# A change to a kernel

A Trainium2 kernel in raw Bass. Each change is traced through the code before it is run; then its result is given, and at the end why.

## The inputs

From the reference program:

~~~python
kernel_name = 'mk_prb_d1_jaxref_r2_07ff84'
_drawn_inputs = setup_inputs
def setup_inputs(seed: int=0):
    np.random.seed(seed)
    _w = jnp.asarray
    def _L0_attn_setup():
        import jax, jax.numpy as jnp
        import numpy as np
        N_HEAD = 16
        Q_DIM = 64
        V_DIM = 64
        WINDOW = 129
        DIL = 1
        key = jax.random.key(seed)
        ks = jax.random.split(key, 9)
        B, N, E = (1, 1024, 512)
        s = 0.02
        return {'x': jax.random.normal(ks[0], (B, N, E), jnp.float32), 'Wq': jax.random.normal(ks[1], (E, N_HEAD * Q_DIM), jnp.float32) * s, 'bq': jax.random.normal(ks[2], (N_HEAD * Q_DIM,), jnp.float32) * s, 'Wk': jax.random.normal(ks[3], (E, N_HEAD * Q_DIM), jnp.float32) * s, 'bk': jax.random.normal(ks[4], (N_HEAD * Q_DIM,), jnp.float32) * s, 'Wv': jax.random.normal(ks[5], (E, N_HEAD * V_DIM), jnp.float32) * s, 'bv': jax.random.normal(ks[6], (N_HEAD * V_DIM,), jnp.float32) * s, 'Wo': jax.random.normal(ks[7], (N_HEAD * V_DIM, E), jnp.float32) * s, 'bo': jax.random.normal(ks[8], (E,), jnp.float32) * s}
    _L0_attn_in = _L0_attn_setup()
    def _L0_ffn_setup():
        import jax, jax.numpy as jnp
        import numpy as np
        D_MODEL = 512
        M = 64
        INNER = 16
        key = jax.random.key(seed)
        ks = jax.random.split(key, 9)
        def init(k, shape, fan_in):
            bound = 1.0 / np.sqrt(fan_in)
            return jax.random.uniform(k, shape, jnp.float32, -bound, bound)
        x = jax.random.normal(ks[0], (16, 2048, D_MODEL), dtype=jnp.float32)
        Win = init(ks[1], (D_MODEL, M), D_MODEL)
        bin_ = init(ks[2], (M,), D_MODEL)
        W1 = init(ks[3], (M, INNER), 1)
        b1 = init(ks[4], (M, INNER), 1)
        W2 = init(ks[5], (M, INNER), INNER)
        b2 = init(ks[6], (M,), INNER)
        Wout = init(ks[7], (M, D_MODEL), M)
        bout = init(ks[8], (D_MODEL,), M)
        return {'x': x, 'Win': Win, 'bin_': bin_, 'W1': W1, 'b1': b1, 'W2': W2, 'b2': b2, 'Wout': Wout, 'bout': bout}
    _L0_ffn_in = _L0_ffn_setup()
    _d = {'L0_attn_x': _L0_attn_in['x'], 'L0_attn_Wq': _L0_attn_in['Wq'], 'L0_attn_bq': _L0_attn_in['bq'], 'L0_attn_Wk': _L0_attn_in['Wk'], 'L0_attn_bk': _L0_attn_in['bk'], 'L0_attn_Wv': _L0_attn_in['Wv'], 'L0_attn_bv': _L0_attn_in['bv'], 'L0_attn_Wo': _L0_attn_in['Wo'], 'L0_attn_bo': _L0_attn_in['bo'], 'L0_ffn_Win': _L0_ffn_in['Win'], 'L0_ffn_bin_': _L0_ffn_in['bin_'], 'L0_ffn_W1': _L0_ffn_in['W1'], 'L0_ffn_b1': _L0_ffn_in['b1'], 'L0_ffn_W2': _L0_ffn_in['W2'], 'L0_ffn_b2': _L0_ffn_in['b2'], 'L0_ffn_Wout': _L0_ffn_in['Wout'], 'L0_ffn_bout': _L0_ffn_in['bout']}
    _x0 = _d['L0_attn_x']
    _d['L0_attn_x'] = jax.random.normal(jax.random.fold_in(jax.random.key(seed), 1), (8, 1024, 512), dtype=_x0.dtype)
    del _x0
    return _d
def setup_inputs(seed=0):
    import zlib
    import numpy as np
    out = dict(_drawn_inputs(seed))
    spreads = {}
    factors = {'L0_attn_bq': 25.596,
     'L0_attn_bk': 41.617,
     'L0_attn_bv': 4.228,
     'L0_attn_bo': 3.025,
     'L0_ffn_bin_': 8.0}
    for name, (base, spread) in spreads.items():
        noise = np.random.default_rng([zlib.crc32(name.encode()), seed]).standard_normal(out[name].shape)
        drawn = base * np.exp(spread * noise) if base else spread * noise
        out[name] = jnp.asarray(drawn.astype(out[name].dtype))
    for name, factor in factors.items():
        out[name] = (out[name] * factor).astype(out[name].dtype)
    return out
~~~

## The kernel

This version passes the check below. Parts that the changes do not touch are left out, as marked.

~~~python
from contextlib import ExitStack
import concourse.bass as bass
from concourse import mybir
F32 = mybir.dt.float32
F32R = mybir.dt.float32r
F16 = mybir.dt.float16
AXIS_X = mybir.AxisListType.X
ALU = mybir.AluOpType
ACT = mybir.ActivationFunctionType
P = 128
def band_attention_ffn(nc, x, Wq, bq, Wk, bk, Wv, bv, Wo, bo, Win, bin_, W1, b1, W2, b2, Wout, bout, out):
    B, N, E = x.shape
    HD = Wq.shape[1]
    D = 64
    PAIRS = HD // P
    M, INNER = W1.shape
    T = N // P
# ... lines 18 to 20 left out
    LINE = N // 2
    EPS = 1e-5
    X_SCALE, W_TOP, V_SCALE, P_SCALE = 2.0 ** 11, 2.0 ** 15, 2.0 ** -17, 2.0 ** 15
    BIAS_TOP, W_FLOOR = 2.0 ** 5, 2.0 ** -36
    ONE_BIT = 2.0 ** 23 + 1.0
    assert (E, N, HD, M, B) == (4 * P, 8 * P, 1024, 64, 8) and HALF + P <= WIN
    with ExitStack() as ctx:
        def sb(name, shape, dt=F32):
            return ctx.enter_context(nc.sbuf_tensor(name, shape, dt))
        def bank(name):
            return ctx.enter_context(nc.psum_tensor(name, [P, 512], F32))
        def sem(name):
            return ctx.enter_context(nc.semaphore(name))
        acc = sb("acc", [P, 2, T, E])
        xn = sb("xn", [P, T, E])
        ffn = xn[:].rearrange("p t e -> p (t e)")
# ... lines 37 to 39 left out
        ffn_g_parts = [sb(f"ffn_g_{part}", [P, LINE], F32R) for part in ("hi", "lo")]
        xT = [sb(f"xT_{part}", [P, KC, N], F16) for part in ("hi", "lo")]
# ... lines 42 to 44 left out
        wo_raw = sb("wo_raw", [P, E])
        wo_split = sb("wo_split", [P, 2, E], F16)
# ... lines 47 to 55 stand in the diff
        v = sb("v", [P, T, 2, 2, D], F16)
        probs = sb("probs", [P, 2, T, WIN])
        pT = [[sb(f"pT{i}_{part}", [P, 2 * LINE], F16) for part in ("hi", "lo")] for i in range(2)]
        o_part = [sb(f"o_part{i}", [P, LINE]) for i in range(2)]
        o_sum = [sb(f"o_sum{i}", [P, LINE]) for i in range(2)]
        oT = [sb(f"oT_{part}", [P, N], F16) for part in ("hi", "lo")]
        mask = sb("mask", [P, WIN])
        ident = sb("ident", [P, P])
        bias_row = sb("bias_row", [P, E])
        bias_2 = sb("bias_2", [P, E])
# ... lines 66 to 78 stand in the diff
        wout_raw = sb("wout_raw", [P, E])
        wout = [sb(f"wout_{part}", [P, E], F32R) for part in ("hi", "lo")]
# ... lines 81 to 91 left out
        ps = [bank(f"ps{i}") for i in range(8)]
# ... lines 93 to 99 left out
        FIRST_XT_BANK = (7, 2, 0, 4)
# ... lines 101 to 106 stand in the diff
        x_quarter = [sem(f"x_quarter_{i}") for i in range(4)]
# ... lines 108 to 119 left out
        wo_hi, wo_lo = sem("wo_hi"), sem("wo_lo")
# ... lines 121 to 124 left out
        scored, masked, max_ready = sem("scored"), sem("masked"), sem("max_ready")
# ... lines 126 to 140 stand in the diff
        pv_done, o_half, o_summed, oT_hi, oT_lo = (sem(s) for s in ("pv_done", "o_half", "o_summed", "oT_hi", "oT_lo"))
# ... lines 142 to 146 left out
        hi, lo = 0, 1
        PASSES = [(hi, hi), (hi, lo), (lo, hi)]
        V_, Q_, K_ = 0, 1, 2
# ... lines 150 to 154 left out
        def f32(a):
# ... lines 156 to 163 stand in the diff
            return range(4 * half, 4 * half + 4)
# ... lines 165 to 184 left out
        def _(sp):
# ... lines 186 to 209 left out
            def load_x(b, half):
                if b - 1 > 0:
# ... lines 212 to 237 stand in the diff
# ... lines 238 to 241 left out
            for i in range(4):
                sp.dma_start(acc[:, 0, 2 * i:2 * i + 2], x_d[0][:, 2 * i:2 * i + 2]).then_inc(x_quarter[i], 16)
                if i == 1:
                    load_raw(V_, 0)
# ... lines 246 to 264 stand in the diff
            def step(n, b, k, proj=True, attend=True, out_proj=True, split=False, split_next=False, last=False):
                next_pair = (k + 1) % PAIRS
                loads_next = proj and not (last and k == PAIRS - 1)
                writes = k == 1 and out_proj
                if split:
                    if k in (2, 3):
                        load_x(b + 1, k - 2)
                    for i in (V_, Q_, K_):
# ... lines 273 to 282 stand in the diff
                            load_kept(n, i, 0)
                    if attend:
# ... lines 285 to 292 stand in the diff
                    load_x(b + 1, 1)
                if loads_next:
                    load_kept(n, V_, next_pair)
# ... lines 296 to 315 left out
# ... lines 316 to 321 stand in the diff
            def inverse_deviation(tiles, done):
                pool.wait_ge(ln_eps, done)
                pool.tensor_tensor(rstd[:, tiles], var_eps[:, tiles], minus_half[:, tiles], ALU.pow).then_inc(ln_rstd, 1)
            def split_low(n, i):
                pool.wait_ge(w_hi, 3 * n + i + 1)
                pool.tensor_scalar(w_raw[:, i], w_raw[:, i], w_scale[:, n, i:i + 1], None, ALU.mult).then_inc(w_raised, 1)
                pool.wait_ge(w_raised, 3 * n + i + 1)
                pool.tensor_tensor(w[lo][:, i], w_raw[:, i], w[hi][:, i], ALU.subtract).then_inc(w_lo, 1)
            def inverse_root(cols, ready, count, done):
                pool.wait_ge(ready, count)
                pool.tensor_tensor(top_inv[:, cols], top_used[:, cols], minus_half[:, cols], ALU.pow).then_inc(done, 1)
# ... lines 333 to 351 left out
            def step(n, b, k, proj=True, attend=True, split=False, split_next=False, last=False, **_):
                j = n - 1
                def normalise_weights(half):
                    pool.wait_ge(norm_ready, 2 * j + half + 1)
                    for h in range(2):
                        for t in tiles_of(half):
                            c = column(t // 2, h, t % 2)
                            pool.tensor_scalar(probs[:, h, t], probs[:, h, t], inv_l[:, c:c + 1], neg_e[:, c:c + 1],
                                               ALU.mult, ALU.add).then_inc(normed, 1)
                def output_low(half):
                    cols = slice(half * LINE, half * LINE + LINE)
                    pool.wait_ge(oT_hi, 2 * j + half + 1)
                    pool.tensor_tensor(oT[lo][:, cols], o_sum[half][:], oT[hi][:, cols], ALU.subtract) \
                        .then_inc(oT_lo, 1)
                def add_biases(p):
                    wait_for_rows(pool, b, 1)
# ... lines 368 to 383 stand in the diff
# ... lines 384 to 391 left out
                if k == 5 and not last:
                    inverse_deviation(slice(0, T), b + 3)
                if k == 1 and proj and b > 0:
                    add_biases(3)
                if attend:
# ... lines 397 to 403 stand in the diff
                    split_low(n + 1, K_)
            run_steps(pool, step)
        @block.scalar
        def _(act):
# ... lines 408 to 420 stand in the diff
                if n > 0:
                    used, count = ((v_proj, 2 * n), (qk_proj, 4 * n - 1), (qk_proj, 4 * n))[i]
                    act.wait_ge(used, count)
                    act.wait_ge(w_got[i], 16 * n)
                act.activation(w[hi][:, i], w_raw[:, i], ACT.Identity, scale=w_scale[:, n, i:i + 1]).then_inc(w_hi, 1)
            def normalise(b, t):
# ... lines 427 to 429 left out
                act.activation(xn[:, t], acc[:, b % 2, t], ACT.Identity, bias=shift[:, t:t + 1],
                               scale=rstd[:, t:t + 1]).then_inc(xn_ready, 1)
            def x_high(b, i):
                half, c = i // KC, i % KC
                act.wait_ge(xT_done, T * b + i + 1)
                act.activation(xT[hi][:, c, half * LINE:half * LINE + LINE], ps[xT_bank(b, i)][:], ACT.Copy) \
                    .then_inc(xT_hi, 1)
# ... lines 437 to 447 stand in the diff
# ... lines 448 to 450 left out
            act.activation(squares[:, 4, 0:KC * M], win_raw[:].rearrange("p k m -> p (k m)"), ACT.Square,
                           accum_out=top[:, 4:5]).then_inc(w_top[4], 1)
# ... lines 453 to 460 left out
            def step(n, b, k, proj=True, attend=True, split=False, split_next=False, last=False, **_):
# ... lines 462 to 531 left out
                def values_high(i):
                    act.wait_ge(v_T, 2 * n + i + 1)
                    act.activation(v[:, 4 * i:4 * i + 4, :, hi, :].rearrange("p c h d -> p (c h) d"),
                                   ps[VT_BANK[i]][:].rearrange("p (c d) -> p c d", d=D), ACT.Copy).then_inc(v_hi, 1)
                ffn = proj
                ln_next = proj and not last
                if ffn and k == 2:
# ... lines 539 to 552 stand in the diff
# ... lines 553 to 562 left out
                if attend:
# ... lines 564 to 570 stand in the diff
# ... lines 571 to 604 left out
                if ffn and k == 0:
                    gather(1)
                if attend:
                    weights_high(1, 1)
                if split_next:
                    split_high(n + 1, V_)
                if ffn and k == 0:
                    relu(0)
# ... lines 613 to 631 left out
                if ffn and k == 1:
                    relu(5)
                if attend:
                    weights_high(3, 1)
                if split_next:
                    split_high(n + 1, Q_)
                if ffn and k == 5:
                    relu(15)
# ... lines 640 to 648 left out
                if attend:
# ... lines 650 to 655 stand in the diff
# ... lines 656 to 670 left out
# ... lines 671 to 682 stand in the diff
        @block.vector
        def _(dve):
            for part in (hi, lo):
# ... lines 686 to 693 left out
            def mean_and_variance(tiles, seen, done):
# ... lines 695 to 698 left out
                cols = slice(tiles[0], tiles[-1] + 1)
# ... lines 700 to 702 left out
            def shift_rows(cols, done):
                dve.wait_ge(ln_rstd, done)
                dve.scalar_tensor_tensor(shift[:, cols], mean_var[:, cols, 0], -1.0, rstd[:, cols],
                                         ALU.mult, ALU.mult).then_inc(ln_shift, 1)
# ... lines 707 to 710 left out
            def x_low(b, i):
                half, c = i // KC, i % KC
                cols = slice(half * LINE, half * LINE + LINE)
# ... lines 714 to 799 stand in the diff
            dve.tensor_scalar(win[:, :, hi], win_raw[:], win_scale[:], None, ALU.mult).then_inc(dve_set, 1)
            dve.tensor_scalar(win_unit[:, 0:1], win_scale[:], X_SCALE, None, ALU.mult).then_inc(win_unit_ready, 1)
            dve.wait_ge(dve_set, 5)
            dve.scalar_tensor_tensor(win[:, :, lo], win_raw[:], win_scale[:], win[:, :, hi],
                                     ALU.mult, ALU.subtract).then_inc(win_ready, 1)
            dve.wait_ge(win_unit_ready, 1)
            dve.reciprocal(win_unit[:, 1:2], win_unit[:, 0:1]).then_inc(win_unit_ready, 1)
            def split_network_out():
                dve.wait_ge(const_in, 16 * N_CONST)
                dve.tensor_copy(wout[hi][:], wout_raw[:]).then_inc(dve_set, 1)
                dve.wait_ge(dve_set, 6)
                dve.tensor_tensor(wout[lo][:], wout_raw[:], f32(wout[hi][:]), ALU.subtract).then_inc(wout_ready, 1)
            def step(n, b, k, proj=True, attend=True, out_proj=True, split_next=False, last=False, **_):
# ... lines 813 to 935 left out
                if ln_next and k == 3:
# ... lines 937 to 944 stand in the diff
# ... lines 945 to 947 left out
                if out_proj:
                    add_output(1)
                if ffn and k == 2:
# ... lines 951 to 958 stand in the diff
# ... lines 959 to 962 left out
                if proj:
# ... lines 964 to 973 stand in the diff
# ... lines 974 to 977 left out
                if out_proj:
# ... lines 979 to 987 stand in the diff
# ... lines 988 to 1015 left out
                if ln_next and k == 3:
                    statistics(b + 1, 4)
                if proj:
                    centre_values()
                if ffn and k == 4:
                    hidden(13)
                if attend:
# ... lines 1023 to 1063 left out
                if proj:
# ... lines 1065 to 1069 left out
                    dve.tensor_tensor(v_back[:], v_new[:], bias_scaled[:, V_, k:k + 1], ALU.add) \
                        .then_inc(v_back_ready, 1)
                if ln_next and k == 5:
                    shift_rows(slice(0, T), b + 3)
                if ffn and k == 0 and b == 0:
                    split_network_out()
            run_steps(dve, step)
        @block.tensor
        def _(pe):
            def transpose_tile(b, i, t):
                c = i % KC
                return pe.transpose(ps[xT_bank(b, i)][:, t % 4 * P:t % 4 * P + P], xn[:, t, c * P:c * P + P], ident[:])
            def transpose_x(b, i):
                wait_for_rows(pe, b, i // KC)
# ... lines 1084 to 1098 stand in the diff
                def scores(tp):
# ... lines 1100 to 1180 left out
                def masks_read(tp):
                    pe.wait_ge(masked, 16 * j + 4 * tp + 4)
# ... lines 1183 to 1188 left out
                if proj:
# ... lines 1190 to 1192 left out
                        pe.wait_ge(qk_lo, 4 * (n - 1) + 2)
# ... lines 1194 to 1203 stand in the diff
                    else:
# ... lines 1205 to 1213 left out
                if attend:
# ... lines 1215 to 1218 left out
                        pe.wait_ge(o_summed, 4 * (j - 1) + 3)
# ... lines 1220 to 1226 stand in the diff
                if proj and k == 0:
                    pe.wait_ge(v_in, 2 * n + 1)
                    transpose_x(b, 5)
# ... lines 1230 to 1235 stand in the diff
# ... lines 1236 to 1265 left out
                if proj:
                    if out_proj:
                        outputs_added(0)
                    elif k == 0:
                        pe.wait_ge(xT_lo, T * b + 6)
# ... lines 1271 to 1276 stand in the diff
# ... lines 1277 to 1279 left out
                if out_proj:
# ... lines 1281 to 1287 left out
                if out_proj:
                    if not attend:
                        pe.wait_ge(o_summed, 4 * (n - 2) + 4)
                    elif k == 0 and proj:
# ... lines 1292 to 1297 stand in the diff
# ... lines 1298 to 1361 left out
                if attend:
# ... lines 1363 to 1378 left out
                    if out_proj:
                        outputs_added(6)
                    transpose_weights(3, 0)
                    if out_proj:
# ... lines 1383 to 1388 stand in the diff
# ... lines 1389 to 1391 left out
                if out_proj:
                    if attend:
                        weights_split(2, 0)
                    project_out(7)
                if attend:
                    weigh_values(3)
                if proj:
                    pe.wait_ge(v_centered, n + 1)
                    if n == 0:
# ... lines 1401 to 1415 left out
                    else:
                        weights_split(3, 0)
                    transpose_values(1)
            run_steps(pe, step)
_INS = ["L0_attn_x", "L0_attn_Wq", "L0_attn_bq", "L0_attn_Wk", "L0_attn_bk", "L0_attn_Wv", "L0_attn_bv", "L0_attn_Wo",
        "L0_attn_bo", "L0_ffn_Win", "L0_ffn_bin_", "L0_ffn_W1", "L0_ffn_b1", "L0_ffn_W2", "L0_ffn_b2", "L0_ffn_Wout",
# ... lines 1422 to 1436 left out
~~~

## The check

Each version is built for the chip and then run in the instruction-level simulator with its race detector on. The run must end, and the outputs must be finite and agree with the reference within bounds. A version can fail by a data race, a semaphore race, a deadlock, NaN or inf, wrong values, a read of memory that it has not written, or a refusal by the build. The simulator fills memory that was never written with NaN and refuses most reads of bytes that still belong to an earlier tile.

## Change 1, to the kernel above

~~~diff
--- before.py
+++ after.py
@@ -47,9 +47,6 @@
         wo = [wo_split[:, part] for part in range(2)]
         w_kept = nc.dram_tensor("w_kept", [PAIRS, P, 3, 2, KC, P], F16, kind="Internal").ap()
         wo_kept = nc.dram_tensor("wo_kept", [PAIRS, P, 2, E], F16, kind="Internal").ap()
-        top_kept = nc.dram_tensor("top_kept", [5, P], F32, kind="Internal").ap()
-        tops_kept = nc.dram_tensor("tops_kept", [P, 3], F32, kind="Internal").ap()
-        bias_kept = nc.dram_tensor("bias_kept", [3 * PAIRS], F32, kind="Internal").ap()
         qT = [sb(f"qT_{part}", [P, N], F32R) for part in ("hi", "lo")]
         kT = [sb(f"kT_{part}", [P, N + 2 * HALF], F32R) for part in ("hi", "lo")]
         vT = sb("vT", [P, N])
@@ -66,13 +63,12 @@
         bias_rows = sb("bias_rows", [3 * PAIRS, P])
         bias_qkv = sb("bias_qkv", [P, 3, PAIRS, 1])
         bias_scaled = sb("bias_scaled", [P, 3, PAIRS])
-        top, top_all, top_of = sb("top", [P, 5]), sb("top_all", [P, 5, P]), sb("top_of", [P, 5])
-        top_used, top_inv, top_dif = sb("top_used", [P, 5]), sb("top_inv", [P, 5]), sb("top_dif", [P, 5])
-        w_scale, win_scale, win_unit = sb("w_scale", [P, PAIRS, 4]), sb("win_scale", [P, 1]), sb("win_unit", [P, 2])
+        top, top_used, top_inv, top_dif = sb("top", [P, 5]), sb("top_used", [P, 5]), sb("top_inv", [P, 5]), sb("top_dif", [P, 5])
+        w_scale, win_scale, win_unit = sb("w_scale", [P, PAIRS + 2, 4]), sb("win_scale", [P, 1]), sb("win_unit", [P, 2])
         unit_s, unit_o = sb("unit_s", [P, PAIRS]), sb("unit_o", [P, PAIRS])
         unit_part = sb("unit_part", [P, 2])
-        bias_top, bias_all = sb("bias_top", [3 * PAIRS, 1]), sb("bias_all", [P, 3, PAIRS])
-        bias_floor = sb("bias_floor", [P, 3, PAIRS])
+        bias_squared = sb("bias_squared", [P, 3, PAIRS])
+        ones = sb("ones", [P, P])
         squares = sb("squares", [P, 5, E], F16)
         win_raw = sb("win_raw", [P, KC, M])
         win = sb("win", [P, KC, 2, M], F16)
@@ -101,6 +97,7 @@
         FFN_IN_BANK = (7, 3)
         FFN_OUT_BANK = ((0, 7), (1, 7), (2, 0), (7, 0))
         BIAS_BANK = 1
+        TOP_BANK, FIRST_TOP_BANK, TOP_COLUMN = 3, (1, 3, 6), 32
         WARM_UP = 28
         bias_rows_in, win_in, const_in = sem("bias_rows_in"), sem("win_in"), sem("const_in")
         bias_T, bias_in = sem("bias_T"), sem("bias_in")
@@ -126,15 +123,10 @@
         exp_done, l_ready, inv_ready, norm_ready = sem("exp_done"), sem("l_ready"), sem("inv_ready"), sem("norm_ready")
         l_scaled = sem("l_scaled")
         w_top = [sem(f"w_top_{s}") for s in ("v", "q", "k", "o", "win")]
-        top_sent, top_in, o_top_sent, o_top_in = sem("top_sent"), sem("top_in"), sem("o_top_sent"), sem("o_top_in")
-        win_top_sent, win_top_in = sem("win_top_sent"), sem("win_top_in")
-        bias_top_set, bias_top_sent, bias_top_in = sem("bias_top_set"), sem("bias_top_sent"), sem("bias_top_in")
-        floor_squared, floor_set = sem("floor_squared"), sem("floor_set")
-        top_summed, top_ready, root_ready, top_split = sem("top_summed"), sem("top_ready"), sem("root_ready"), sem("top_split")
-        o_top_summed, o_top_ready, o_root_ready = sem("o_top_summed"), sem("o_top_ready"), sem("o_root_ready")
-        win_top_summed, win_top_ready, win_root_ready = sem("win_top_summed"), sem("win_top_ready"), sem("win_root_ready")
-        o_top_split, win_top_split = sem("o_top_split"), sem("win_top_split")
-        w_scaled, o_scaled, win_scaled = sem("w_scaled"), sem("o_scaled"), sem("win_scaled")
+        top_sum, top_ready, root_ready, top_split = sem("top_sum"), sem("top_ready"), sem("root_ready"), sem("top_split")
+        win_top_sum, win_top_ready, win_root_ready = sem("win_top_sum"), sem("win_top_ready"), sem("win_root_ready")
+        win_top_split, w_scaled, win_scaled = sem("win_top_split"), sem("w_scaled"), sem("win_scaled")
+        ones_set, bias_squares = sem("ones_set"), sem("bias_squares")
         bias_ready, unit_s_ready, unit_o_ready = sem("bias_ready"), sem("unit_s_ready"), sem("unit_o_ready")
         win_unit_ready, w_raised, wo_raised = sem("win_unit_ready"), sem("w_raised"), sem("wo_raised")
         normed, p_T, pT_hi, pT_lo = sem("normed"), sem("p_T"), sem("pT_hi"), sem("pT_lo")
@@ -156,8 +148,12 @@
             return a.bitcast(F32)
         def scales_of(pair, i):
             return 1 if pair == 0 and i == V_ else 2 + pair
-        def tops_of(pair, i):
-            return 1 if pair == 0 and i == V_ else 3 + pair
+        def output_scales_of(pair):
+            return 4 + pair
+        def scaled_in(step):
+            return step + 3
+        def tops_of_step(n):
+            return slice(0 if n < PAIRS - 1 else 3, 4 if 0 < n <= PAIRS else 3)
         def column(tp, h, i):
             return 4 * tp + 2 * h + i
         def tiles_of(half):
@@ -212,26 +208,6 @@
                     sp.wait_ge(stored[half], 16 * (b - 1))
                 tiles = slice(4 * half, 4 * half + 4)
                 sp.dma_start(acc[:, b % 2, tiles], x_d[b][:, tiles]).then_inc(x_in[half], 16)
-            def send_top(i, sent):
-                sp.dma_start(top_kept[i].rearrange("(p o) -> p o", o=1), top[:, i:i + 1]).then_inc(sent, 16)
-            def spread_top(i, sent, count, done):
-                sp.wait_ge(sent, 16 * count)
-                sp.dma_start(top_all[:, i], top_kept[i].rearrange("(o p) -> o p", o=1).broadcast_to([P, P]))                     .then_inc(done, 16)
-            def share_tops(pair):
-                for i in (V_, Q_, K_):
-                    sp.wait_ge(w_top[i], pair + 1)
-                if pair == 1:
-                    sp.wait_ge(top_summed, 2)
-                sp.dma_start(tops_kept, top[:, 0:3]).then_inc(top_sent, 16)
-                sp.wait_ge(top_sent, 16 * tops_of(pair, K_))
-                sp.dma_start(top_all[:, 0:3].rearrange("p i q -> p (i q)"), tops_kept
-                             .rearrange("(o p) i -> o (p i)", o=1).broadcast_to([P, 3 * P])).then_inc(top_in, 16)
-            def share_output_top(pair):
-                sp.wait_ge(w_top[3], pair + 1)
-                if pair > 0:
-                    sp.wait_ge(o_top_summed, pair)
-                send_top(3, o_top_sent)
-                spread_top(3, o_top_sent, pair + 1, o_top_in)
             def load_network(u):
                 rows = slice(u * M, u * M + M)
                 sp.dma_start(ffn_bin[rows], bin_.rearrange("(m o) -> m o", o=1)).then_inc(const_in, 16)
@@ -246,19 +222,7 @@
             load_raw(Q_, 0)
             load_raw(K_, 0)
             sp.dma_start(win_raw[:], Win.rearrange("(k p) m -> p k m", p=P)).then_inc(win_in, 16)
-            sp.wait_ge(w_top[V_], 1)
-            send_top(0, top_sent)
             load_network(0)
-            spread_top(0, top_sent, 1, top_in)
-            sp.wait_ge(w_top[Q_], 1)
-            send_top(1, top_sent)
-            sp.wait_ge(w_top[K_], 1)
-            send_top(2, top_sent)
-            sp.wait_ge(w_top[4], 1)
-            send_top(4, win_top_sent)
-            spread_top(1, top_sent, 3, top_in)
-            spread_top(2, top_sent, 3, top_in)
-            spread_top(4, win_top_sent, 1, win_top_in)
             load_network(1)
             sp.dma_start(bias_row[:], bo.rearrange("(o e) -> o e", o=1).broadcast_to([P, E])).then_inc(const_in, 16)
             sp.dma_start(bias_2[:], bout.rearrange("(o e) -> o e", o=1).broadcast_to([P, E])).then_inc(const_in, 16)
@@ -273,10 +237,6 @@
                         keep_weights(n, i, k)
                         if split_next:
                             load_raw(i, k + 1)
-                    if attend:
-                        share_output_top(k - 1)
-                    if split_next:
-                        share_tops(k + 1)
                     if not split_next:
                         for i in (V_, Q_, K_):
                             sp.wait_ge(w_got[i], 16 * (n + 1))
@@ -285,8 +245,6 @@
                         keep_output(n, k - 1)
                     load_output_raw(k, n)
                     return
-                if n == PAIRS:
-                    share_output_top(PAIRS - 1)
                 if k == 2:
                     store(b - 1, 1)
                 if k == 3 and not last:
@@ -316,6 +274,7 @@
         def _(pool):
             pool.memset(ident[:], 0.0).then_inc(pool_set, 1)
             pool.memset(minus_half[:], -0.5).then_inc(pool_set, 1)
+            pool.memset(ones[:], 1.0).then_inc(ones_set, 1)
             pool.wait_ge(pool_set, 1)
             pool.affine_select(out=ident[:], in_=ident[:], compare_op=ALU.not_equal, fill=1.0, base=0,
                                pattern=[[-1, P]], channel_multiplier=1).then_inc(ident_set, 1)
@@ -368,16 +327,16 @@
                     for t in (p, p + 4):
                         pool.tensor_tensor(acc[:, b % 2, t], acc[:, b % 2, t], bias_row[:], ALU.add) \
                             .then_inc(bias_added, 1)
-                if attend and n <= PAIRS:
-                    inverse_root(slice(3, 4), o_top_ready, j + 1, o_root_ready)
                 if attend:
                     normalise_weights(0)
-                if split_next:
-                    inverse_root(slice(0, 3), top_ready, scales_of(n + 1, K_), root_ready)
+                if 0 < n <= PAIRS:
+                    inverse_root(tops_of_step(n), top_ready, scaled_in(n), root_ready)
                 if k == 1 and proj and b > 0:
                     add_biases(2)
                 if attend:
                     normalise_weights(1)
+                if n == 0:
+                    inverse_root(tops_of_step(0), top_ready, scaled_in(0), root_ready)
                 if split_next:
                     split_low(n + 1, V_)
                     split_low(n + 1, Q_)
@@ -397,7 +356,7 @@
                     output_low(1)
                 if attend and n <= PAIRS:
                     pool.wait_ge(wo_hi, j + 1)
-                    pool.tensor_scalar(wo_raw[:], wo_raw[:], w_scale[:, j, 3:4], None, ALU.mult).then_inc(wo_raised, 1)
+                    pool.tensor_scalar(wo_raw[:], wo_raw[:], w_scale[:, j + 2, 3:4], None, ALU.mult).then_inc(wo_raised, 1)
                     pool.wait_ge(wo_raised, j + 1)
                     pool.tensor_tensor(wo[lo][:], wo_raw[:], wo[hi][:], ALU.subtract).then_inc(wo_lo, 1)
                 if split_next:
@@ -408,13 +367,13 @@
             def weights_top(n, i):
                 act.wait_ge(w_in[i], 16 * (n + 1))
                 if n > 0:
-                    act.wait_ge(top_sent, 16 * tops_of(n - 1, K_))
+                    act.wait_ge(top_sum, scales_of(n - 1, K_))
                 act.activation(squares[:, i], w_raw[:, i].rearrange("p k c -> p (k c)"), ACT.Square,
                                accum_out=top[:, i:i + 1]).then_inc(w_top[i], 1)
             def output_top(pair):
                 act.wait_ge(wo_in, 16 * (pair + 1))
                 if pair > 0:
-                    act.wait_ge(o_top_sent, 16 * pair)
+                    act.wait_ge(top_sum, output_scales_of(pair - 1))
                 act.activation(squares[:, 3], wo_raw[:], ACT.Square, accum_out=top[:, 3:4]).then_inc(w_top[3], 1)
             def split_high(n, i):
                 act.wait_ge(w_scaled, scales_of(n, i))
@@ -437,11 +396,11 @@
             for i, m in enumerate((bv, bq, bk)):
                 rows = slice(i * PAIRS, i * PAIRS + PAIRS)
                 act.dma_start(bias_rows[rows], m.rearrange("(h p) -> h p", p=P)).then_inc(bias_rows_in, 16)
-            act.wait_ge(bias_top_set, 1)
-            act.dma_start(bias_kept.rearrange("(r o) -> r o", o=1), bias_top[:]).then_inc(bias_top_sent, 16)
-            act.wait_ge(bias_top_sent, 16)
-            act.dma_start(bias_all[:].rearrange("p i h -> p (i h)"), bias_kept.rearrange("(o r) -> o r", o=1)
-                          .broadcast_to([P, 3 * PAIRS])).then_inc(bias_top_in, 16)
+            act.wait_ge(bias_T, 1)
+            act.activation(bias_qkv[:, V_].rearrange("p h o -> p (h o)"), ps[BIAS_BANK][:, 0:PAIRS],
+                           ACT.Copy, scale=X_SCALE * V_SCALE).then_inc(bias_in, 1)
+            act.activation(bias_qkv[:, Q_:].rearrange("p i h o -> p (i h o)"),
+                           ps[BIAS_BANK][:, PAIRS:3 * PAIRS], ACT.Copy, scale=X_SCALE).then_inc(bias_in, 1)
             weights_top(0, V_)
             weights_top(0, Q_)
             weights_top(0, K_)
@@ -539,14 +498,6 @@
                     pass
                 if proj:
                     value_lines(0)
-                if k == 0 and b == 0:
-                    act.wait_ge(bias_T, 1)
-                    act.activation(bias_qkv[:, V_].rearrange("p h o -> p (h o)"), ps[BIAS_BANK][:, 0:PAIRS],
-                                   ACT.Copy, scale=X_SCALE * V_SCALE).then_inc(bias_in, 1)
-                    act.activation(bias_qkv[:, Q_:].rearrange("p i h o -> p (i h o)"),
-                                   ps[BIAS_BANK][:, PAIRS:3 * PAIRS], ACT.Copy, scale=X_SCALE).then_inc(bias_in, 1)
-                if attend and n <= PAIRS:
-                    output_top(j)
                 if ffn and k == 4:
                     relu(13)
                 if ffn and k == 0:
@@ -564,7 +515,9 @@
                     exps(1)
                 if ln_next and k == 7:
                     normalise(b + 1, 5)
-                if split_next:
+                if attend and n <= PAIRS:
+                    output_top(j)
+                if split_next and attend:
                     for i in (V_, Q_, K_):
                         weights_top(n + 1, i)
                 if proj:
@@ -650,6 +603,9 @@
                     output_half(2)
                 if ffn and k == 5:
                     network_high()
+                if n == 0:
+                    for i in (V_, Q_, K_):
+                        weights_top(n + 1, i)
                 if proj:
                     values_high(0)
                 if ffn and k == 1:
@@ -671,12 +627,12 @@
                 if attend:
                     output_high(1)
                 if attend and n <= PAIRS:
-                    act.wait_ge(o_scaled, j + 1)
+                    act.wait_ge(w_scaled, output_scales_of(j))
                     if T * j > 0:
                         act.wait_ge(out_done, T * j)
                     if j > 0:
                         act.wait_ge(wo_got, 16 * j)
-                    act.activation(wo[hi][:], wo_raw[:], ACT.Identity, scale=w_scale[:, j, 3:4]).then_inc(wo_hi, 1)
+                    act.activation(wo[hi][:], wo_raw[:], ACT.Identity, scale=w_scale[:, j + 2, 3:4]).then_inc(wo_hi, 1)
                 if split_next:
                     split_high(n + 1, K_)
             run_steps(act, step)
@@ -714,86 +670,65 @@
                 dve.wait_ge(xT_hi, T * b + i + 1)
                 dve.tensor_tensor(xT[lo][:, c, cols], ps[xT_bank(b, i)][:], xT[hi][:, c, cols], ALU.subtract) \
                     .then_inc(xT_lo, 1)
-            def sum_tops(cols, summed, ready, count, floor=None):
-                tops = top_all[:, cols]
-                if cols.stop - cols.start == 3:
-                    tops = top_all[:, cols].rearrange("p i q -> p (i q)").rearrange("p (q i) -> p i q", i=3)
-                dve.tensor_reduce(top_of[:, cols], tops, AXIS_X, ALU.add).then_inc(summed, 1)
-                dve.wait_ge(summed, count)
-                if floor is None:
-                    dve.tensor_scalar(top_used[:, cols], top_of[:, cols], W_TOP ** -2, (W_FLOOR / W_TOP) ** 2,
-                                      ALU.mult, ALU.max).then_inc(ready, 1)
-                else:
-                    dve.scalar_tensor_tensor(top_used[:, cols], top_of[:, cols], W_TOP ** -2, floor,
-                                             ALU.mult, ALU.max).then_inc(ready, 1)
+            def read_tops(cols, bank, done, count, ready):
+                dve.wait_ge(done, count)
+                dve.tensor_scalar(top_used[:, cols], ps[bank][:, TOP_COLUMN + cols.start:TOP_COLUMN + cols.stop],
+                                  W_TOP ** -2, (W_FLOOR / W_TOP) ** 2, ALU.mult, ALU.max).then_inc(ready, 1)
             def power_of_two(cols, scale, split, ready, count):
                 dve.scalar_tensor_tensor(top_dif[:, cols], top_inv[:, cols], ONE_BIT, top_inv[:, cols],
                                          ALU.mult, ALU.subtract).then_inc(split, 1)
                 dve.wait_ge(split, count)
                 dve.scalar_tensor_tensor(scale, top_inv[:, cols], ONE_BIT, top_dif[:, cols],
                                          ALU.mult, ALU.subtract).then_inc(ready, 1)
-            def weight_tops(pair, first, last):
-                count = scales_of(pair, last - 1)
-                dve.wait_ge(top_in, 16 * tops_of(pair, last - 1))
-                if pair > 0:
-                    dve.wait_ge(root_ready, scales_of(pair - 1, K_))
-                sum_tops(slice(first, last), top_summed, top_ready, count, bias_floor[:, first:last, pair])
-            def weight_scales(pair, first, last):
-                count = scales_of(pair, last - 1)
-                dve.wait_ge(root_ready, count)
-                power_of_two(slice(first, last), w_scale[:, pair, first:last], top_split, w_scaled, count)
-            def output_tops(pair):
-                dve.wait_ge(o_top_in, 16 * (pair + 1))
-                if pair > 0:
-                    dve.wait_ge(o_root_ready, pair)
-                sum_tops(slice(3, 4), o_top_summed, o_top_ready, pair + 1)
-            def output_scale(pair):
-                dve.wait_ge(o_root_ready, pair + 1)
-                power_of_two(slice(3, 4), w_scale[:, pair, 3:4], o_top_split, o_scaled, pair + 1)
-                dve.wait_ge(o_scaled, pair + 1)
+            def step_scales(n):
+                cols = tops_of_step(n)
+                dve.wait_ge(root_ready, scaled_in(n))
+                power_of_two(cols, w_scale[:, n + 1, cols], top_split, w_scaled, scaled_in(n))
+                if n < PAIRS - 1:
+                    biases_and_unit(n + 1)
+                if n > 0:
+                    output_unit(n - 1)
+            def output_unit(pair):
+                dve.wait_ge(w_scaled, output_scales_of(pair))
                 dve.scalar_tensor_tensor(unit_part[:, 1:2], w_scale[:, pair, V_:V_ + 1], X_SCALE * V_SCALE,
-                                         w_scale[:, pair, 3:4], ALU.mult, ALU.mult).then_inc(unit_o_ready, 1)
+                                         w_scale[:, pair + 2, 3:4], ALU.mult, ALU.mult).then_inc(unit_o_ready, 1)
                 dve.wait_ge(unit_o_ready, 2 * pair + 1)
                 dve.reciprocal(unit_o[:, pair:pair + 1], unit_part[:, 1:2]).then_inc(unit_o_ready, 1)
             def biases_and_unit(pair):
                 dve.wait_ge(w_scaled, scales_of(pair, K_))
-                dve.wait_ge(bias_in, 2)
                 dve.tensor_tensor(bias_scaled[:, :, pair], bias_qkv[:, :, pair, 0], w_scale[:, pair, 0:3], ALU.mult) \
                     .then_inc(bias_ready, 1)
                 dve.scalar_tensor_tensor(unit_part[:, 0:1], w_scale[:, pair, Q_:Q_ + 1], X_SCALE ** 2,
                                          w_scale[:, pair, K_:K_ + 1], ALU.mult, ALU.mult).then_inc(unit_s_ready, 1)
                 dve.wait_ge(unit_s_ready, 2 * pair + 1)
                 dve.reciprocal(unit_s[:, pair:pair + 1], unit_part[:, 0:1]).then_inc(unit_s_ready, 1)
-            dve.wait_ge(bias_rows_in, 16 * 3)
-            dve.tensor_reduce(bias_top[:], bias_rows[:], AXIS_X, ALU.max, apply_absolute_value=True) \
-                .then_inc(bias_top_set, 1)
+            dve.wait_ge(bias_in, 2)
+            dve.scalar_tensor_tensor(bias_squared[:, V_], bias_qkv[:, V_, :, 0], (X_SCALE * V_SCALE * BIAS_TOP) ** -2,
+                                     bias_qkv[:, V_, :, 0], ALU.mult, ALU.mult).then_inc(bias_squares, 1)
+            dve.scalar_tensor_tensor(bias_squared[:, Q_:], bias_qkv[:, Q_:, :, 0], (X_SCALE * BIAS_TOP) ** -2,
+                                     bias_qkv[:, Q_:, :, 0], ALU.mult, ALU.mult).then_inc(bias_squares, 1)
             for t in tiles_of(0):
                 statistics(0, t)
             mean_and_variance(tiles_of(0), 4, 1)
+            read_tops(slice(0, 1), FIRST_TOP_BANK[0], top_sum, 1, top_ready)
             shift_rows(slice(0, 4), 1)
+            dve.wait_ge(root_ready, 1)
+            power_of_two(slice(0, 1), w_scale[:, 0, 0:1], top_split, w_scaled, 1)
             first_rows(2)
             first_rows(3)
-            dve.wait_ge(bias_top_in, 16)
-            dve.tensor_tensor(bias_all[:], bias_all[:], bias_all[:], ALU.mult).then_inc(floor_squared, 1)
-            dve.wait_ge(floor_squared, 1)
-            dve.tensor_scalar(bias_floor[:], bias_all[:], (BIAS_TOP * W_TOP) ** -2, (W_FLOOR / W_TOP) ** 2,
-                              ALU.mult, ALU.max).then_inc(floor_set, 1)
-            dve.wait_ge(floor_set, 1)
             statistics(0, 4)
-            weight_tops(0, V_, V_ + 1)
             x_low(0, 0)
-            weight_scales(0, V_, V_ + 1)
             for i in range(1, 4):
                 statistics(0, 4 + i)
                 x_low(0, i)
-            weight_tops(0, Q_, K_ + 1)
+            read_tops(slice(1, 3), FIRST_TOP_BANK[1], top_sum, 2, top_ready)
             mean_and_variance(tiles_of(1), T, 2)
-            weight_scales(0, Q_, K_ + 1)
+            dve.wait_ge(root_ready, 2)
+            power_of_two(slice(1, 3), w_scale[:, 0, 1:3], top_split, w_scaled, 2)
             shift_rows(slice(4, T), 2)
             first_rows(6)
             first_rows(7)
-            dve.wait_ge(win_top_in, 16)
-            sum_tops(slice(4, 5), win_top_summed, win_top_ready, 1)
+            read_tops(slice(4, 5), FIRST_TOP_BANK[2], win_top_sum, 1, win_top_ready)
             dve.wait_ge(win_root_ready, 1)
             power_of_two(slice(4, 5), win_scale[:], win_top_split, win_scaled, 1)
             dve.wait_ge(win_scaled, 1)
@@ -937,8 +872,6 @@
                     statistics(b + 1, 0)
                 if ffn and k == 5:
                     hidden(14)
-                if attend and n <= PAIRS:
-                    output_tops(j)
                 if out_proj:
                     add_output(0)
                 if attend:
@@ -951,8 +884,6 @@
                     hidden(7)
                 if attend:
                     denominators(0)
-                if split_next:
-                    weight_tops(n + 1, V_, K_ + 1)
                 if ffn and k == 0:
                     x_low(b, 6)
                     x_low(b, 7)
@@ -964,10 +895,13 @@
                     qk_low(0)
                 if ffn and k == 0:
                     network_line(0)
-                if attend and n <= PAIRS:
-                    output_scale(j)
+                if 0 < n < PAIRS:
+                    read_tops(tops_of_step(n), TOP_BANK, top_sum, scaled_in(n), top_ready)
                 if out_proj:
                     add_output(2)
+                if n == PAIRS:
+                    read_tops(tops_of_step(n), TOP_BANK, top_sum, scaled_in(n), top_ready)
+                if out_proj:
                     add_output(3)
                 if ln_next and k == 7:
                     x_low(b + 1, 0)
@@ -979,9 +913,8 @@
                     add_output(4)
                 if attend:
                     denominators(1)
-                if split_next:
-                    weight_scales(n + 1, V_, K_ + 1)
-                    biases_and_unit(n + 1)
+                if 0 < n <= PAIRS:
+                    step_scales(n)
                 if ffn and k == 1:
                     hidden(3)
                 if ln_next and k == 4:
@@ -1017,6 +950,9 @@
                     statistics(b + 1, 4)
                 if proj:
                     centre_values()
+                if n == 0:
+                    read_tops(tops_of_step(0), FIRST_TOP_BANK[0], top_sum, scaled_in(0), top_ready)
+                    step_scales(0)
                 if ffn and k == 4:
                     hidden(13)
                 if attend:
@@ -1084,15 +1020,43 @@
                 for t in tiles_of(i // KC):
                     last = transpose_tile(b, i, t)
                 last.then_inc(xT_done, 1)
+            def sum_tops(cols, bank, pair, done):
+                out = ps[bank][:, TOP_COLUMN + cols.start:TOP_COLUMN + cols.stop]
+                weights = cols.start < 3
+                last = pe.matmul(out, ones[:], top[:, cols], start=True, stop=not weights, skip_group_check=True)
+                if weights:
+                    biases = slice(cols.start, min(cols.stop, 3))
+                    last = pe.matmul(ps[bank][:, TOP_COLUMN + biases.start:TOP_COLUMN + biases.stop], ones[:],
+                                     bias_squared[:, biases, pair], start=False, stop=True, skip_group_check=True)
+                last.then_inc(done, 1)
+            def sum_step_tops(n, bank):
+                if n < PAIRS - 1:
+                    for i in (V_, Q_, K_):
+                        pe.wait_ge(w_top[i], n + 2)
+                if n > 0:
+                    pe.wait_ge(w_top[3], n)
+                sum_tops(tops_of_step(n), bank, n + 1, top_sum)
             pe.wait_ge(ident_set, 1)
             for i in range(WARM_UP):
                 pe.transpose(ps[V_BANK[0]][:, 0:P], ident[:], ident[:])
+            pe.wait_ge(bias_rows_in, 16 * 3)
+            pe.transpose(ps[BIAS_BANK][:, 0:3 * PAIRS], bias_rows[:], ident[0:3 * PAIRS, 0:3 * PAIRS]).then_inc(bias_T, 1)
+            pe.wait_ge(ones_set, 1)
+            pe.wait_ge(bias_squares, 2)
+            pe.wait_ge(w_top[V_], 1)
+            sum_tops(slice(0, 1), FIRST_TOP_BANK[0], 0, top_sum)
             for t, ready, count in ((2, xn_first, 1), (0, xn_ready, 1), (3, xn_first, 2), (1, xn_ready, 2)):
                 pe.wait_ge(ready, count)
                 for i in range(KC):
                     last = transpose_tile(0, i, t)
                     if t == 1:
                         last.then_inc(xT_done, 1)
+            pe.wait_ge(w_top[Q_], 1)
+            pe.wait_ge(w_top[K_], 1)
+            sum_tops(slice(1, 3), FIRST_TOP_BANK[1], 0, top_sum)
+            pe.wait_ge(w_top[4], 1)
+            pe.matmul(ps[FIRST_TOP_BANK[2]][:, TOP_COLUMN + 4:TOP_COLUMN + 5], ones[:], top[:, 4:5], start=True, stop=True) \
+                .then_inc(win_top_sum, 1)
             def step(n, b, k, proj=True, attend=True, out_proj=True, split=False, last=False, **_):
                 j, o = n - 1, n - 2
                 ln_next = proj and not last
@@ -1194,10 +1158,6 @@
                     elif n >= 2:
                         pe.wait_ge(o_summed, 4 * (j - 1) + 1)
                     project(V_, 0, v_proj, ps[V_BANK[0]])
-                if n == 0:
-                    pe.wait_ge(bias_rows_in, 16 * 3)
-                    pe.transpose(ps[BIAS_BANK][:, 0:3 * PAIRS], bias_rows[:], ident[0:3 * PAIRS, 0:3 * PAIRS]) \
-                        .then_inc(bias_T, 1)
                 if proj and k == 0:
                     if n == 0:
                         pe.wait_ge(xT_lo, 1)
@@ -1220,7 +1180,7 @@
                     scores(0)
                     if n == 1:
                         pe.wait_ge(ffn_s_in, 2 * b + 2)
-                        pe.wait_ge(bias_in, 1)
+                        pe.wait_ge(top_ready, scaled_in(0))
                     else:
                         pe.wait_ge(o_summed, 4 * (j - 1) + 4)
                     scores(1)
@@ -1230,6 +1190,8 @@
                 if proj:
                     if n >= 1:
                         pe.wait_ge(v_lo, 2 * j + 2)
+                    if n == 0:
+                        pe.wait_ge(win_top_ready, 1)
                     project_qk(0)
                 if out_proj:
                     if not proj:
@@ -1271,6 +1233,9 @@
                     else:
                         pe.wait_ge(v_in, 2 * n + 1)
                     project_qk(1)
+                if 0 < n < PAIRS:
+                    masks_read(1)
+                    sum_step_tops(n, TOP_BANK)
                 if proj and k == 0:
                     if attend:
                         masks_read(2)
@@ -1292,6 +1257,10 @@
                         pe.wait_ge(xT_lo, T * b + 7)
                     else:
                         masks_read(1)
+                    if n == PAIRS:
+                        sum_step_tops(n, TOP_BANK)
+                    if n <= PAIRS:
+                        pe.wait_ge(top_ready, scaled_in(n))
                     project_out(3)
                 if proj and ln_next and k == 7:
                     masks_read(2)
@@ -1383,6 +1352,8 @@
                         outputs_added(3)
                     if k == 0 and proj:
                         pe.wait_ge(ffn_s_in, 2 * b + 2)
+                    if n == 1:
+                        pe.wait_ge(top_ready, scaled_in(n))
                     transpose_weights(3, 1)
                 if proj:
                     qk_split(2)
@@ -1395,6 +1366,8 @@
                     project_out(7)
                 if attend:
                     weigh_values(3)
+                if n == 0:
+                    sum_step_tops(n, FIRST_TOP_BANK[0])
                 if proj:
                     pe.wait_ge(v_centered, n + 1)
                     if n == 0:
~~~

### Trace

1. Hunks in order.
- Setup: DRAM `top_kept`, `tops_kept`, `bias_kept` go, as do `top_all`, `top_of`, `bias_top`, `bias_all`, `bias_floor`. `w_scale` grows to `PAIRS + 2` rows. `bias_squared` [P,3,8] and `ones` [P,P] are new.
- Banks: `TOP_BANK` 3, `FIRST_TOP_BANK` (1, 3, 6), `TOP_COLUMN` 32.
- Semaphores: one chain `top_sum`/`top_ready`/`root_ready`/`top_split`/`w_scaled`, a `win_*` chain, `ones_set`, `bias_squares`.
- Helpers: `output_scales_of`, `scaled_in`, `tops_of_step`.
- SP: all top sends and spreads removed.
- Pool: `ones` memset; one `inverse_root` per step; output scale read at row `j + 2`.
- ACT: waits on `top_sum`; the bias copies move to the preamble; `output_top` and, at n = 0, `weights_top` move later in the step.
- DVE: `read_tops` from PSUM, `step_scales`, `output_unit`, `bias_squared`.
- PE: the bias transpose moves to the preamble; `sum_tops`, `sum_step_tops`; new `top_ready` and `win_top_ready` waits.

2. Counts. The preamble sums give `top_sum` 1 (V) and 2 (Q, K). Step n gives `scaled_in(n)` = n + 3: step 0 gives 3, step 7 gives 10, step 8 gives 11. `scales_of(1)` = 3 is step 0. `output_scales_of(0)` = 4 is step 1, and `output_scales_of(7)` = 11 is step 8. One engine increments each semaphore of the chain in program order.

3. Columns and rows. `tops_of_step` is 0:3 at n = 0, 0:4 for 1 to 6, 3:4 for 7 and 8. `w_scale[:, n + 1, cols]`: step 1 writes row 2, columns 0:3 for pair 2 and column 3 for output pair 0. The readers use `j + 2` = 2 for j = 0; step 8 writes row 9 of 10. Every pair row 0 to 7 gets columns 0:3 from the preamble or from steps 0 to 6.

4. Arithmetic. `ones` is the fp32 stationary, so every partition gets the column total. `start=True` on 0:4 sets those bits; `start=False` on 0:3 adds the bias squares. The V factor undoes `X_SCALE * V_SCALE`, the Q and K factor undoes `X_SCALE`, and both divide by `BIAS_TOP` squared. A sum replaces a maximum, so the scale can only be smaller. With weights near 0.02 the norm is about 5 and the bias term about 0.18 for bq: no material shift. At n = 7 and 8 the group is one matmul with start and stop.

5. Does the clearing of a bank's bits break another group? The Trainium skill's PSUM page says a first matmul clears bits over the 2 KiB bank, not data. In bank 1 the 24 bias columns need no further accumulation, and they have been read: PE waits `bias_squares` 2, which follows DVE's `bias_in` 2. In bank 3 the sum follows `masks_read(1)`, so the finished scores there have been consumed.

6. Operand legality. DVE reads one PSUM input in `read_tops`. `bias_squared` is SBUF to SBUF with equal shapes [P,8] and [P,2,8]. Pool touches only SBUF. PE operands are SBUF fp32, its output one bank. `ones` is written before `ones_set`, and PE waits for it.

7. Preamble cycle? ACT issues the bias DMAs, then waits `bias_T`; PE gives it after `ident_set` and `bias_rows_in`. ACT gives `bias_in`, DVE `bias_squares`; PE then needs `w_top[V_]`, which ACT does next. DVE's `read_tops` for V precedes `shift_rows`, so Pool is served in either order of its first root and first deviation. PE's Q, K and Win sums follow `xT_done` 4 and need only ACT's preamble squares. Pool's own preamble lines are left out. No cycle shows in what is printed.

8. First banks reused too soon? At n = 0 PE waits `win_top_ready` 1 before `project_qk(0)`. The DVE instruction giving it follows `power_of_two(slice(1, 3))`, which waited `root_ready` 2 and therefore `top_ready` 2. So that one wait covers banks 3 and 6. Earlier PE writes use `V_BANK[0]` and the banks of `transpose_x(b, 4)` and `transpose_x(b, 5)`; the bank tables are left out. Bank 1's second use, `sum_step_tops(0, 1)`, is ordered behind the first read by the same wait.

9. Bank 1 after step 0. The old `bias_in` wait stood before `scores(1)` at n = 1, marking that as the next user. It is now `top_ready` 3, given by DVE's read of step 0. That is at least as strong, since the bias reads came before `bias_squares`.

10. Bank 3 for n = 1: the sum follows `masks_read(1)`. The next guarded user is `transpose_weights(3, 1)`, where later steps wait `outputs_added(3)`; it now waits `top_ready` 4. For n = 2 to 7 `project_out(3)` waits `top_ready` n + 3. For n = 8 PE takes the branch `xT_lo` 15, so the transposed x in that bank is consumed; it then sums, waits `top_ready` 11 and projects. Closed for each trip.

11. Middle-step deadlock, n = 3? PE waits `w_top` 5 and `w_top[3]` 3. ACT gives those after `exps(1)`, with `top_sum` 5 from step 2 already there. `exps(1)` needs tile pair 1's maxima, and those feed `denominators(0)` for tiles 0 to 3, ahead of DVE's `read_tops`. Between `add_output(1)` and `denominators(0)` only `hidden(7)` stands, so the maxima come no later than `add_output(1)`; DVE cannot be stuck at an output PE issues after the sum without ACT having been fed. Pool's root follows `normalise_weights(0)`, fed by `denominators(0)`. DVE asks for `root_ready` only after `denominators(1)`. No cycle in the printed lines.

12. Step 0 and step 8 cycles? At n = 0 ACT squares pair 1 before `values_high(0)`; PE sums before its `v_centered` wait; DVE reads after `centre_values`; Pool roots before `split_low(1, V_)`. `values_high` needs `v_T`, which comes after the sum, so the order agrees. Whether `qk_split(2)` needs DVE work behind the read lies in lines left out. At n = 8 DVE runs `x_low(b, 6)` and `add_output(2)` before reading, and PE's wait on `xT_lo` 15 fits that.

13. Removed waits on DVE. The explicit `root_ready` guard before overwriting `top_used` is gone, but `step_scales(n - 1)` waited `root_ready` n + 2 on the same engine. Pool rewrites `top_inv` only after `top_ready` n + 3, issued after `output_unit` or `biases_and_unit` waited `w_scaled`. `biases_and_unit` loses `bias_in`, covered by DVE's preamble wait.

14. Overwriting `top`. `weights_top(n + 1)` waits `top_sum` n + 2 and `output_top(j)` the same value, both the previous step's PE reads. At n = 0 it waits 2, the Q and K sum. SP loses its `w_top` waits; raw weights change only in and after `split_low`, which follows `w_hi`, behind ACT's squares on the FIFO queue.

15. Weighing. The riskiest new access is the sum in shared bank 3; `masks_read(1)` before it and `top_ready` before `project_out(3)` and `transpose_weights(3, 1)` close it. The remaining risk is a step-0 cycle or a bank clash through lines left out. The forecast is that the version passes.

Verdict before the run: it passes the check (chance of passing: 77 in 100).

### Result

The version deadlocked.

~~~text
DeadlockException: Deadlock detected!
simulate(): machine quiescent with 10 timeline(s) still parked — deadlock:
  Core 0: DVE waits for ACT, ACT waits for DVE.
  Core 0: DVE is stuck at I-8810 (EventSemaphore, just before kernel.py:821): qk_hi (Sem151) is 2 and must be >= 3. ACT I-2524 (Activation, kernel.py:468) would add 1, but comes 4 instructions after I-2518, where ACT is stuck; 253 more instructions would add to it.
  Core 0: ACT is stuck at I-2518 (EventSemaphore, just before kernel.py:384): w_scaled (Sem174) is 2 and must be >= 3. DVE I-8825 (TensorScalarPtr, kernel.py:681) would add 1, but comes 8 instructions after I-8810, where DVE is stuck; 8 more instructions would add to it.
  Core 0: PE is stuck at I-16908 (EventSemaphore, just before kernel.py:1084): qk_lo (Sem152) is 2 and must be >= 3. DVE I-8811 (TensorScalarPtr, kernel.py:821) would add 1, but comes 1 instruction after I-8810, where DVE is stuck; 253 more instructions would add to it.
  Core 0: SP is stuck at I-85 (DMACopy, kernel.py:186): w_lo (Sem139) is 3 and must be >= 4. PL I-800 (TensorTensor, kernel.py:288) would add 1, but comes 2 instructions after I-796, where PL is stuck; 20 more instructions would add to it.
  Core 0: PL 
~~~

## Trying a fix

ACT is parked at `w_scaled` 2, needing 3: `split_high(1, V_)` in step 0. DVE, which gives the third, is parked ahead of it on `qk_hi` 3, which ACT gives only 4 instructions past its wait. Moreover, `w_scaled` 3 needs `root_ready` 3, `top_ready` 3 and `top_sum` 3, and PE's `sum_step_tops(0, ...)` needs `w_top` 2. The change moved `weights_top(n + 1, i)` for `n == 0` to just before `values_high(0)`, behind ACT's own V and Q splits, so ACT waits for itself. Moving only DVE's block cannot cure that. The `split_high` of Q has the same slip; that of K already follows the squares. A repair must put both splits behind the step-0 squares. The end of ACT's step, before K, also leaves `values_high` ahead of them. The PL line is cut.

~~~diff
--- before.py
+++ after.py
@@ -560,5 +560,5 @@
                 if attend:
                     weights_high(1, 1)
-                if split_next:
+                if split_next and n > 0:
                     split_high(n + 1, V_)
                 if ffn and k == 0:
@@ -587,5 +587,5 @@
                 if attend:
                     weights_high(3, 1)
-                if split_next:
+                if split_next and n > 0:
                     split_high(n + 1, Q_)
                 if ffn and k == 5:
@@ -635,4 +635,7 @@
                     act.activation(wo[hi][:], wo_raw[:], ACT.Identity, scale=w_scale[:, j + 2, 3:4]).then_inc(wo_hi, 1)
                 if split_next:
+                    if n == 0:
+                        split_high(n + 1, V_)
+                        split_high(n + 1, Q_)
                     split_high(n + 1, K_)
             run_steps(act, step)
~~~

ACT now gives `qk_hi` 3 and then `w_top` 2 before it asks for `w_scaled` 3. The splits keep the order V, Q, K, so the counts of `w_hi` that Pool uses still fit, and no space is added. Pool reaches its later step-0 work later, which printed lines show as harmless. The main risk is a second cycle: a `qk_low` behind DVE's read that PE needs before its sum would be in left-out lines. A pass is likelier than not. Chance of passing: 72 in 100.

The patched version passed the check.

The run confirms that the two moved splits end the deadlock, with PE's sum and DVE's `step_scales(0)` left in place; nothing was run on a chip. The patch cures the fault and gives up the early place of the step-0 V and Q splits on ACT.

"printed lines show as harmless" overstates: Pool's lines 384 to 391 are left out, so that was a guess. The feared `qk_low` cycle did not appear. No other place had to be mended for the version to pass the check.

## Why change 1 failed

The deciding rule is that ScalarE's queue is strict FIFO, from the Trainium skill's PSUM page: an instruction queued below a wait cannot satisfy it, even through other engines. The skill's page on hangs lists unsatisfiable waits, so a chip would hang too.

Before the change, `weights_top(n + 1, i)` stood right after `exps(1)` and `normalise` under `if split_next:`, above all three splits, in step 0 as well. DVE's `weight_scales` likewise followed `denominators(1)`, well above `centre_values()`.

The trace in hindsight. Step 12 failed. It put ACT's squares "before `values_high(0)`" and Pool's root "before `split_low(1, V_)`", and concluded that "the order agrees". ACT's own consumers of the new scale, `split_high(n + 1, V_)` and `split_high(n + 1, Q_)`, were never placed, though both stand in the printed kernel above `values_high(0)` and need `w_scaled` 3 by step 2's count.

Step 14 is false for step 0: it has `w_hi` come "behind ACT's squares on the FIFO queue", but there pair 1's V and Q splits precede the squares. In the patched version they follow them.

Step 12 left `qk_split(2)` to unseen lines, and step 15 listed a step-0 cycle only as a leftover risk. The self-wait needed none of the omitted lines. Step 11's middle trip could not show it: from step 1 the squares follow `exps(1)`, above the V and Q splits.

To carry over. When a change moves a producer later on an in-order engine for one special step, look at every wait that now stands above it on that same engine for that step, and follow each wait's semaphore chain round to see whether it returns to an instruction queued below the wait.
